# A change to a kernel

A Trainium2 kernel in Tile for eight cores. Each change is traced through the code before it is run; then its result is given, and at the end why.

## The inputs

From the reference program:

~~~python
kernel_name = 'mk_prb_d1_jaxref_r4_0c5936'
_drawn_inputs = setup_float32
def setup_float32(seed: int=0):
    np.random.seed(seed)
    _w = jnp.asarray
    def _L0_attn_setup():
        import jax, jax.numpy as jnp
        import numpy as np
        HIDDEN = 512
        KEY = 512
        EPS = 1e-05
        key = jax.random.key(0)
        k1, k2, k3 = jax.random.split(key, 3)
        B, S = (4, 512)
        x = jax.random.normal(k1, (B, S, HIDDEN), dtype=jnp.float32)
        bq = 1.0 / np.sqrt(HIDDEN)
        qkv = jax.random.uniform(k2, (HIDDEN, KEY * 3), minval=-bq, maxval=bq, dtype=jnp.float32)
        bo = 1.0 / np.sqrt(KEY)
        o_proj = jax.random.uniform(k3, (KEY, HIDDEN), minval=-bo, maxval=bo, dtype=jnp.float32)
        gamma = jnp.ones((HIDDEN,), dtype=jnp.float32)
        beta = jnp.zeros((HIDDEN,), dtype=jnp.float32)
        return {'x': x, 'qkv': qkv, 'o_proj': o_proj, 'gamma': gamma, 'beta': beta}
    _L0_attn_in = _L0_attn_setup()
    def _L0_ffn_setup():
        import jax, jax.numpy as jnp
        import numpy as np
        def _sparsify_2to4(h):
            B, S, I = h.shape
            g = h.reshape(B, S, I // 4, 4)
            a = jnp.abs(g)
            _, idx = jax.lax.top_k(a, 2)
            pos = jnp.arange(4)
            mask = (pos == idx[..., 0:1]) | (pos == idx[..., 1:2])
            return (g * mask.astype(g.dtype)).reshape(B, S, I)
        key = jax.random.key(0)
        k1, k2, k3, k4 = jax.random.split(key, 4)
        B, S, H, I = (4, 512, 512, 2048)
        x = jax.random.normal(k1, (B, S, H), dtype=jnp.float32)
        w_gate = jax.random.normal(k2, (H, I), dtype=jnp.float32) / np.sqrt(H)
        w_up = jax.random.normal(k3, (H, I), dtype=jnp.float32) / np.sqrt(H)
        w_down = jax.random.normal(k4, (I, H), dtype=jnp.float32) / np.sqrt(I)
        return {'x': x, 'w_gate': w_gate, 'w_up': w_up, 'w_down': w_down}
    _L0_ffn_in = _L0_ffn_setup()
    _d = {'L0_attn_x': _L0_attn_in['x'], 'L0_attn_qkv': _L0_attn_in['qkv'], 'L0_attn_o_proj': _L0_attn_in['o_proj'], 'L0_attn_gamma': _L0_attn_in['gamma'], 'L0_attn_beta': _L0_attn_in['beta'], 'L0_ffn_w_gate': _L0_ffn_in['w_gate'], 'L0_ffn_w_up': _L0_ffn_in['w_up'], 'L0_ffn_w_down': _L0_ffn_in['w_down']}
    _x0 = _d['L0_attn_x']
    _d['L0_attn_x'] = jax.random.normal(jax.random.fold_in(jax.random.key(0), 1), (1, 2048, 512), dtype=_x0.dtype)
    del _x0
    return _d
def setup_float32(seed=0):
    import zlib
    import numpy as np
    out = dict(_drawn_inputs(seed))
    spreads = {'L0_attn_gamma': (1.0, 0.6), 'L0_attn_beta': (0.0, 0.526)}
    factors = {'L0_attn_qkv': 3.124, 'L0_attn_o_proj': 2.993}
    for name, (base, spread) in spreads.items():
        noise = np.random.default_rng([zlib.crc32(name.encode()), seed]).standard_normal(out[name].shape)
        drawn = base * np.exp(spread * noise) if base else spread * noise
        out[name] = jnp.asarray(drawn.astype(out[name].dtype))
    for name, factor in factors.items():
        out[name] = (out[name] * factor).astype(out[name].dtype)
    return out
def setup_inputs():
    return {k: jnp.asarray(v).astype(jnp.bfloat16) for k, v in setup_float32(0).items()}
~~~

## The kernel

This version passes the check below.

~~~python
from concourse import mybir
import concourse.bass as bass
from concourse.libnrt import PhysicalAddress
from concourse.replica_groups import get_dma_mask_from_physical, logical_to_physical_core_id
F32 = mybir.dt.float32
BF16 = mybir.dt.bfloat16
I32 = mybir.dt.int32
ALU = mybir.AluOpType
ACTF = mybir.ActivationFunctionType
ENG = mybir.EngineType
AX = mybir.AxisListType
C = 8
R = 256
H = 512
KC = H // 128
NB = 16
ENGINES = 8
EPS = 1e-5
NEG = -1e30
SCALE = 1.0 / (512.0 ** 0.5)
BANKS = [[0], [1], [2], [3, 5], [4, 6, 7]]
PIECES = [[(0, 256), (256, 512)], [(0, 256), (256, 448), (448, 512)]]
def input_shard_spec():
    return {"L0_attn_o_proj": (None, "hbm")}
def kernel(tc, ins, outs):
    nc = tc.nc
    x = ins["L0_attn_x"].rearrange("a (r c) h -> (a c) r h", c=C)
    qkv, wo = ins["L0_attn_qkv"], ins["L0_attn_o_proj"]
    gam, bet = ins["L0_attn_gamma"], ins["L0_attn_beta"]
    w_gate, w_up, w_down = ins["L0_ffn_w_gate"], ins["L0_ffn_w_up"], ins["L0_ffn_w_down"]
    out = outs[0].rearrange("a (t r c) h -> (a t) r c h", t=2, c=C)
    with (
        tc.sbuf_pool(name="once", bufs=1) as P,
        tc.sbuf_pool(name="work", bufs=2) as W,
        tc.psum_pool(name="ps", bufs=5) as PS,
        tc.psum_pool(name="pf", bufs=3) as PF,
    ):
        walls = [P.tile([128, C, 256], BF16, name=n) for n in ("wall_a", "wall_v")]
        zT_all = [
            P.tile([128, C, 16, KC, 8], BF16, name="zT_all0"),
            P.tile([128, C, KC, 128], BF16, name="zT_all1"),
        ]
        z_all = [P.tile([128, 8, H], BF16, name=f"z_all{t}") for t in range(2)]
        o_tiles = [[P.tile([128, C, 256], BF16, name=f"o_all{t}{n}") for n in range(2)] for t in range(2)]
        rows = P.tile([128, 2, H], BF16, name="rows")
        gb = P.tile([128, 128], BF16, name="gb")
        wg = [P.tile([128, KC, 512], BF16, name=f"wg{g}") for g in range(4)]
        wu = [P.tile([128, KC, 512], BF16, name=f"wu{g}") for g in range(4)]
        wd = [P.tile([128, 4, H], BF16, name=f"wd{g}") for g in range(4)]
        def load_w(eng, tiles, w, g, k0=0, k1=KC):
            return eng.dma_start(
                out=tiles[g][:, k0:k1, :],
                in_=w[k0 * 128:k1 * 128, g * 512:(g + 1) * 512].rearrange("(k p) i -> p k i", p=128),
            )
        xt = P.tile([128, 2, H], BF16, name="xt")
        wqv = P.tile([128, 2, 512], BF16, name="wqv")
        wk = P.tile([128, 2, 512], BF16, name="wk")
        wos = P.tile([128, KC, 256], BF16, name="wos")
        def load_gu(g):
            return load_w(nc.sync, wg, w_gate, g), load_w(nc.sync, wu, w_up, g)
        def load_d(g):
            return nc.sync.dma_start(out=wd[g][:], in_=w_down[g * 512:(g + 1) * 512, :].rearrange("(p e) h -> p e h", e=4))
        def hold(inst, producer, why):
            tc.add_manual_dep(
                inst.ins, producer.ins.name,
                mybir.DependencyInfo(mybir.DependencyClass.Sync, mybir.DependencyReason.DATA), reason=why,
            )
        groups = [list(range(C))]
        with (
            tc.collective(
                replica_groups=groups,
                shared_outs=[v[:] for v in walls + zT_all + z_all] + [v[:] for w in o_tiles for v in w],
                sems=7 + len(PIECES[0]) + len(PIECES[1]),
            ) as cc,
            tc.manual_schedule(engines={ENG.PE, ENG.SP, ENG.Pool, ENG.DVE, ENG.Activation}),
        ):
            for arm in tc.SwitchCoreId([ENG.SP], n=128):
                me = arm.logical % C
                hb, half = me // 2, me % 2
                for t in range(2):
                    nc.sync.dma_start(out=xt[:, t, :], in_=x[me, t * 128:(t + 1) * 128, :])
                nc.sync.dma_start(out=wqv[:, 0, :], in_=qkv[hb * 128:(hb + 1) * 128, 0:512])
                for a in range(2):
                    lo = half * 256 + a * 128
                    nc.sync.dma_start(out=wk[:, a, :], in_=qkv[lo:lo + 128, 512:1024])
                    load_w(nc.sync, wg, w_gate, 0, 2 * a, 2 * a + 2)
                nc.sync.dma_start(out=wqv[:, 1, :], in_=qkv[hb * 128:(hb + 1) * 128, 1024:1536])
            load_w(nc.sync, wu, w_up, 0)
            nc.gpsimd.memset(gb[:], 0.0)
            for i, v in enumerate((gam, bet)):
                nc.sync.dma_start(out=gb[4 * i:4 * i + 4, :], in_=v.rearrange("(k p) -> k p", k=KC))
            for i, v in enumerate((gam, bet)):
                nc.sync.dma_start(out=rows[:, i, :], in_=v.rearrange("(a h) -> a h", a=1).broadcast_to([128, H]))
            nc.sync.dma_start(
                out=wos[:],
                in_=wo.rearrange("(k p) o -> p k o", p=128),
            )
            load_w(nc.sync, wg, w_gate, 1)
            load_w(nc.sync, wu, w_up, 1)
            V, G = nc.vector, nc.gpsimd
            sent, o_sems = cc.sems[6], iter(cc.sems[7:])
            iw = P.tile([128, 128], F32, name="iw")
            ip = P.tile([128, 1], I32, name="ip")
            nc.gpsimd.iota(iw[:], pattern=[[1, 128]], base=0, channel_multiplier=0, allow_small_or_imprecise_dtypes=True)
            nc.gpsimd.iota(ip[:], pattern=[[0, 1]], base=0, channel_multiplier=1)
            ipa = P.tile([128, 1], I32, name="ipa")
            ipb = P.tile([128, 1], I32, name="ipb")
            ipf = P.tile([128, 1], F32, name="ipf")
            key = P.tile([128, 1], F32, name="key")
            keyb = P.tile([128, 1], F32, name="keyb")
            onesq = P.tile([128, 128], BF16, name="onesq")
            V.memset(onesq[:], 1.0)
            ramp = P.tile([128, 512], BF16, name="ramp")
            V.memset(ramp[:], 0.0)
            epsb = P.tile([128, 2], F32, name="epsb")
            V.memset(epsb[:, 0:1], EPS)
            V.memset(epsb[:, 1:2], EPS * EPS)
            ident = P.tile([128, 128], BF16, name="ident")
            V.tensor_copy(out=ipf[:], in_=ip[:])
            V.tensor_scalar(out=ident[:], in0=iw[:], scalar1=ipf[:], scalar2=None, op0=ALU.is_equal)
            V.tensor_scalar(out=ipa[:], in0=ip[:], scalar1=15, scalar2=3, op0=ALU.bitwise_and, op1=ALU.logical_shift_left)
            V.tensor_scalar(out=ipb[:], in0=ip[:], scalar1=4, scalar2=None, op0=ALU.logical_shift_right)
            G.tensor_copy(out=key[:], in_=ipa[:])
            G.tensor_copy(out=keyb[:], in_=ipb[:])
            G.tensor_tensor(out=key[:], in0=key[:], in1=keyb[:], op=ALU.add)
            mask8 = P.tile([128, 16, 8], BF16, name="mask8")
            G.tensor_scalar(
                out=mask8[:].rearrange("p t c -> p (t c)"), in0=iw[:], scalar1=key[:], scalar2=NEG, op0=ALU.is_lt, op1=ALU.mult
            )
            pidg = nc.gpsimd.partition_id()
            mask = P.tile([128, 2, 32], BF16, name="mask")
            nc.gpsimd.memset(mask[:, 0, 16:32], 0.0)
            nc.gpsimd.memset(mask[:, 1, 0:16], NEG)
            for j in range(2):
                nc.gpsimd.tensor_copy(
                    out=mask[:, j, 16 * j:16 * j + 16], in_=mask8[:, :, bass.ds(pidg, 1)].rearrange("p t c -> p (t c)")
                )
            stats = P.tile([128, 3, 6], F32, name="stats")
            mv = P.tile([128, 2, 2], F32, name="mv")
            sd = P.tile([128, 2], F32, name="sd")
            rs = P.tile([128, 4, 2], F32, name="rs")
            ratio = P.tile([128, 2], BF16, name="ratio")
            nmr = P.tile([128, 2], F32, name="nmr")
            y = P.tile([128, 2, H], BF16, name="y")
            xn = P.tile([128, 2, H], BF16, name="xn")
            resid = P.tile([128, 2, H], F32, name="resid")
            mean, var = mv[:, :, 0], mv[:, :, 1]
            def rstd(t, i, j):
                V.bn_aggr(out=mv[:, t, :], in_=stats[:, i:j, :])
                nc.scalar.activation(out=sd[:, t:t + 1], in_=var[:, t:t + 1], func=ACTF.Sqrt, bias=epsb[:, 0:1])
            def normalise(t):
                V.reciprocal(out=rs[:, 0, t:t + 1], in_=sd[:, t:t + 1])
                V.tensor_scalar(
                    out=xn[:, t, :], in0=xt[:, t, :], scalar1=mean[:, t:t + 1], scalar2=rs[:, 0, t:t + 1],
                    op0=ALU.subtract, op1=ALU.mult,
                )
            V.bn_stats(out=stats[:, 0, :], in_=xt[:, 0, :])
            rstd(0, 0, 1)
            V.bn_stats(out=stats[:, 1, :], in_=xt[:, 1, 0:256])
            normalise(0)
            V.bn_stats(out=stats[:, 2, :], in_=xt[:, 1, 256:512])
            def transpose4(src, evac, pool=PF, tag="pf"):
                ps = pool.tile([128, KC, 128], BF16, name=tag, tag=tag)
                for k in range(KC):
                    nc.tensor.transpose(ps[:, k, :], src(k), ident[:])
                evac(ps)
            wT = P.tile([128, 4, KC, 128], BF16, name="wT")
            def wt(i, src, evac):
                transpose4(lambda k: src[:, k * 128:(k + 1) * 128], lambda ps: evac(out=wT[:, i, :, :], in_=ps[:]), PS, "sc")
            idle = PS.tile([128, 512], F32, name="sc", tag="sc")
            for _ in range(6):
                nc.tensor.matmul(idle[:], onesq[:], ramp[:], start=True, stop=True)
            xnT = P.tile([128, KC, R], BF16, name="xnT")
            zT = [P.tile([128, 16, KC, 8], BF16, name="zT0"), P.tile([128, KC, 128], BF16, name="zT1")]
            zT_rows = [zT[0][:].rearrange("p r k b -> p k b r"), zT[1][:]]
            xqT = P.tile([128, KC, R], BF16, name="xqT")
            def rows_T(t, n):
                def evac(ps):
                    for k in range(0, KC, n):
                        V.tensor_copy(out=xnT[:, k:k + n, t * 128:(t + 1) * 128], in_=ps[:, k:k + n, :])
                transpose4(lambda k: xn[:, t, k * 128:(k + 1) * 128], evac)
            wt(0, wqv[:, 0, :], nc.scalar.copy)
            rstd(1, 1, 3)
            wt(1, wk[:, 0, :], nc.scalar.copy)
            nc.tensor.matmul(idle[:, 0:256], onesq[:], ramp[:, 0:256], start=True, stop=True)
            rows_T(0, 2)
            wt(2, wk[:, 1, :], nc.scalar.copy)
            normalise(1)
            nc.scalar.activation(out=rs[:, 2, :], in_=var, func=ACTF.Sqrt, bias=epsb[:, 1:2], scale=1.0 + EPS)
            warm = P.tile([128, 1], F32, name="warm")
            nc.scalar.activation(out=warm[:], in_=epsb[:, 0:1], func=ACTF.Silu)
            pa = PS.tile([128, 256], F32, name="sc", tag="sc")
            def query_slice():
                for a in range(2):
                    for k in range(KC):
                        nc.tensor.matmul(pa[:, a * 128:(a + 1) * 128], wT[:, 0, k, :], wT[:, 1 + a, k, :], start=k == 0, stop=k == KC - 1)
            hidden = {0: (P.tile([128, 4, R], BF16, name="h0"), W.tile([128, 4, R], BF16, name="a", tag="a"))}
            gates0 = [PF.tile([128, 2, R], F32, name="pf", tag="pf") for _ in range(2)]
            def gate0(k0, e2, r):
                for e in range(2):
                    for k in (k0, k0 + 1):
                        nc.tensor.matmul(
                            gates0[e2][:, e, r], wg[0][:, k, 2 * e2 + e::4], xnT[:, k, r],
                            start=(k, r.start, e) == (0, 0, 0), stop=k == KC - 1, skip_group_check=True,
                        )
            for k0, e2 in ((0, 0), (0, 1), (2, 0)):
                gate0(k0, e2, slice(0, 128))
            rows_T(1, 4)
            gate0(2, 1, slice(0, 128))
            query_slice()
            wt(3, wqv[:, 1, :], V.tensor_copy)
            for e2 in range(2):
                for k0 in (0, 2):
                    gate0(k0, e2, slice(128, R))
            V.reciprocal(out=rs[:, 2, :], in_=rs[:, 2, :])
            V.tensor_tensor(out=ratio[:], in0=sd[:], in1=rs[:, 2, :], op=ALU.mult)
            wmine = P.tile([128, 2, 256], BF16, name="wmine")
            def project(ps, w, e2):
                for e in range(2):
                    for k in range(KC):
                        nc.tensor.matmul(ps[:, e, :], w[:, k, 2 * e2 + e::4], xnT[:, k, :], start=k == 0, stop=k == KC - 1)
            def project_up(g, e2):
                pu = PS.tile([128, 2, R], F32, name="sc", tag="sc")
                project(pu, wu[g], e2)
                return pu
            def silu(pg):
                s = W.tile([128, 2, R], F32, name="s", tag="s")
                nc.scalar.activation(out=s[:], in_=pg[:], func=ACTF.Silu)
                return s
            up00 = project_up(0, 0)
            silus = [silu(v) for v in gates0]
            nc.scalar.copy(out=wmine[:, 0, :], in_=pa[:])
            ratios = P.tile([128, 2, 128], BF16, name="ratios")
            V.tensor_copy(out=ratios[:], in_=ratio[:, :, None].broadcast_to([128, 2, 128]))
            psr = PS.tile([128, R], F32, name="sc", tag="sc")
            for t in range(2):
                nc.tensor.matmul(psr[:, t * 128:(t + 1) * 128], ratios[:, t, :], ident[:], start=True, stop=True)
            ratioT = P.tile([128, R], BF16, name="ratioT")
            nc.scalar.copy(out=ratioT[:], in_=psr[:])
            psg = PS.tile([128, 2 * KC], F32, name="sc", tag="sc")
            nc.tensor.matmul(psg[:], gb[:], ident[:, 0:2 * KC], start=True, stop=True)
            gbc = P.tile([128, 2 * KC], F32, name="gbc")
            gsc = P.tile([128, KC], F32, name="gsc")
            for t in range(2):
                src, by = xnT[:, :, t * 128:(t + 1) * 128], ratioT[:, None, t * 128:(t + 1) * 128].broadcast_to([128, KC, 128])
                if t == 0:
                    src, by = (v.rearrange("p k (b r) -> p k b r", r=16) for v in (src, by))
                G.tensor_tensor(out=zT_rows[t], in0=src, in1=by, op=ALU.mult)
            V.tensor_copy(out=gbc[:], in_=psg[:])
            V.tensor_scalar(out=gsc[:], in0=gbc[:, 0:KC], scalar1=SCALE, scalar2=None, op0=ALU.mult)
            V.tensor_scalar(out=rs[:, 3, :], in0=rs[:, 0, :], scalar1=1.0, scalar2=None, op0=ALU.add)
            V.scalar_tensor_tensor(out=nmr[:], in0=mean, scalar=-1.0, in1=rs[:, 0, :], op0=ALU.mult, op1=ALU.mult)
            z = P.tile([128, 2, H], BF16, name="z")
            nm2 = P.tile([128, 2], F32, name="nm2")
            V.scalar_tensor_tensor(out=nm2[:], in0=mean, scalar=-1.0, in1=rs[:, 2, :], op0=ALU.mult, op1=ALU.mult)
            for t in range(2):
                nc.scalar.activation(out=z[:, t, :], in_=xt[:, t, :], func=ACTF.Identity, scale=rs[:, 2, t:t + 1], bias=nm2[:, t:t + 1])
            def second_norm(t):
                V.tensor_tensor(out=z[:, t, :], in0=z[:, t, :], in1=rows[:, 0, :], op=ALU.mult)
                V.tensor_tensor(out=y[:, t, :], in0=z[:, t, :], in1=rows[:, 1, :], op=ALU.add)
            def value_slice():
                ps = PS.tile([128, 256], F32, name="sc", tag="sc")
                for k in range(KC):
                    nc.tensor.matmul(ps[:], wT[:, 3, k, :], wos[:, k, :], start=k == 0, stop=k == KC - 1)
                nc.scalar.copy(out=wmine[:, 1, :], in_=ps[:])
            def exchange_weights(i):
                inc = cc.remote_dma_broadcast_einops(walls[i][:], wmine[:, i, :], remote_sem=cc.sems[i], repeat="R p f -> S p R f")
                cc.wait_inc(cc.sems[i], inc, acquire=[walls[i][:]])
            def exchange_keys(t):
                inc = cc.remote_dma_broadcast_einops(
                    zT_all[t][:].rearrange("p c r k b -> p c (r k b)" if t == 0 else "p c k r -> p c (k r)"),
                    zT[t][:].rearrange("p r k b -> p (r k b)" if t == 0 else "p k r -> p (k r)"),
                    remote_sem=cc.sems[2 + t], repeat="R p f -> S p R f",
                )
                cc.wait_inc(cc.sems[2 + t], inc, acquire=[zT_all[t][:]])
            def queries(t):
                for k in range(KC):
                    q = xqT[:, k, t * 128:(t + 1) * 128]
                    G.tensor_scalar(
                        out=q.rearrange("p (b r) -> p b r", r=16) if t == 0 else q, in0=zT_rows[t][:, k],
                        scalar1=gbc[:, k:k + 1], scalar2=gbc[:, KC + k:KC + k + 1], op0=ALU.mult, op1=ALU.add,
                    )
            hs = [P.tile([128, 4, R], BF16, name=f"hs{g}") for g in range(4)]
            marks, counts = {}, {}
            def gate(g, e2):
                if e2 == 0:
                    hidden[g] = (P.tile([128, 4, R], BF16, name=f"h{g}"), W.tile([128, 4, R], BF16, name="a", tag="a"))
                pg = PF.tile([128, 2, R], F32, name="pf", tag="pf")
                project(pg, wg[g], e2)
                return silu(pg)
            def up(g, e2, s, pu=None):
                if pu is None:
                    pu = project_up(g, e2)
                marks[g, e2] = V.tensor_tensor(out=hidden[g][0][:, 2 * e2:2 * e2 + 2, :], in0=s[:], in1=pu[:], op=ALU.mult)
            def gate_up(g, e2):
                up(g, e2, gate(g, e2))
            def magnitude(g, e2):
                h, a = hidden[g]
                nc.scalar.activation(out=a[:, 2 * e2:2 * e2 + 2, :], in_=h[:, 2 * e2:2 * e2 + 2, :], func=ACTF.Abs)
            def compare(g):
                _, a = hidden[g]
                c = W.tile([128, 6, R], BF16, name="c", tag="c")
                counts[g] = (c, W.tile([128, 4, R], BF16, name="t", tag="t"), W.tile([128, 4, R], BF16, name="n", tag="n"))
                V.tensor_tensor(out=c[:, 1:4, :], in0=a[:, 0:3, :], in1=a[:, 1:4, :], op=ALU.is_ge)
                yield
                V.tensor_tensor(out=c[:, 4:6, :], in0=a[:, 0:2, :], in1=a[:, 2:4, :], op=ALU.is_ge)
                yield
                V.tensor_tensor(out=c[:, 0, :], in0=a[:, 0, :], in1=a[:, 3, :], op=ALU.is_lt)
                yield
            def select(g, adds, engs):
                h, _ = hidden[g]
                c, t, n = counts[g]
                adds[0].tensor_tensor(out=t[:, 0:2, :], in0=c[:, 1:3, :], in1=c[:, 4:6, :], op=ALU.add)
                yield
                adds[1].tensor_tensor(out=t[:, 2:4, :], in0=c[:, 4:6, :], in1=c[:, 2:4, :], op=ALU.add)
                yield
                V.tensor_tensor(out=n[:, 0:2, :], in0=t[:, 0:2, :], in1=c[:, 0:2, :], op=ALU.is_gt)
                V.tensor_tensor(out=n[:, 2, :], in0=t[:, 2, :], in1=c[:, 3, :], op=ALU.is_le)
                V.tensor_tensor(out=n[:, 3, :], in0=t[:, 3, :], in1=c[:, 0, :], op=ALU.is_le)
                for e2, eng in enumerate(engs):
                    sl = slice(2 * e2, 2 * e2 + 2)
                    eng.tensor_tensor(out=hs[g][:, sl, :], in0=n[:, sl, :], in1=h[:, sl, :], op=ALU.mult)
                yield
            zK = P.tile([128, KC, 8, C, 16], BF16, name="zK")
            def block_keys(b, k):
                src = zT_all[0][:, :, :, k, b] if b < 8 else zK[:, k, b - 8, :, :]
                return src.rearrange("p c r -> p (c r)")
            def relay(ks, copy):
                for k in ks:
                    copy(out=zK[:, k, :, :, :], in_=zT_all[1][:, :, k, :].rearrange("p c (b r) -> p b c r", r=16))
            load_gu(2)
            load_gu(3)
            exchange_weights(0)
            for t in range(2):
                exchange_keys(t)
            for t in range(2):
                queries(t)
            up(0, 0, silus[0], up00)
            up(0, 1, silus[1])
            value_slice()
            for e2 in range(2):
                magnitude(0, e2)
            for t in range(2):
                second_norm(t)
            silus = [gate(1, e2) for e2 in range(2)]
            up(1, 0, silus[0])
            magnitude(1, 0)
            list(compare(0))
            up(1, 1, silus[1])
            magnitude(1, 1)
            hold(load_d(0), marks[1, 1], "weights behind the exchanges")
            load_d(1)
            list(select(0, (V, V), (G, G)))
            def exchange_values(t):
                inc = cc.remote_dma_broadcast_einops(
                    z_all[t][:],
                    y[:, t, :], remote_sem=cc.sems[4 + t], repeat="R (b t) h -> S (R t) b h", sizes={"b": 8, "t": 16},
                )
                cc.wait_inc(cc.sems[4 + t], inc, acquire=[z_all[t][:]])
            exchange_values(0)
            for t in range(2):
                G.tensor_scalar(
                    out=resid[:, t, :], in0=xt[:, t, :], scalar1=rs[:, 3, t:t + 1], scalar2=nmr[:, t:t + 1], op0=ALU.mult, op1=ALU.add
                )
            gate_up(2, 0)
            magnitude(2, 0)
            list(compare(1))
            gate_up(2, 1)
            hold(load_d(2), marks[2, 1], "weights between the exchanges")
            load_d(3)
            magnitude(2, 1)
            list(select(1, (V, V), (G, G)))
            exchange_weights(1)
            exchange_values(1)
            gate_up(3, 0)
            magnitude(3, 0)
            list(compare(2))
            gate_up(3, 1)
            relay((2,), G.tensor_copy)
            list(select(2, (V, V), (G, G)))
            qT = P.tile([128, KC, R], BF16, name="qT")
            for k2 in range(KC):
                pq = PS.tile([128, R], F32, name="sc", tag="sc")
                for k in range(KC):
                    nc.tensor.matmul(
                        pq[:], walls[0][:, 2 * k + k2 // 2, (k2 % 2) * 128:(k2 % 2) * 128 + 128], xqT[:, k, :],
                        start=k == 0, stop=k == KC - 1,
                    )
                nc.scalar.activation(out=qT[:, k2, :], in_=pq[:], func=ACTF.Copy, scale=gsc[:, k2:k2 + 1])
            magnitude(3, 1)
            relay((0, 3), nc.scalar.copy)
            relay((1,), V.tensor_copy)
            parts = compare(3)
            next(parts)
            nc.scalar.preload_act_table_set("natural_log_exp_and_others")
            mx2 = P.tile([128, 2, R], BF16, name="mx2")
            mx = P.tile([128, R], BF16, name="mx")
            rmax = P.tile([128, 2], F32, name="rmax")
            nmax = P.tile([128, 2, 128], BF16, name="nmax")
            pT = [P.tile([128, 512], BF16, name=f"pT{i}") for i in range(5)]
            psum2 = P.tile([128, NB // 2, R], BF16, name="psum2")
            pair, pexp, bank = {}, {}, {}
            for i, pairs in enumerate(BANKS):
                o = 0
                for m in pairs:
                    bank[m] = i, o
                    o += 2 * (R - 32 * m)
            sbank = {}
            def scores(m):
                i, o = bank[m]
                w = R - 32 * m
                if o == 0:
                    sbank[i] = PS.tile([128, 512], F32, name="sc", tag="sc")
                pair[m] = sbank[i][:, o:o + 2 * w].rearrange("p (j w) -> p j w", j=2)
                pexp[m] = pT[i][:, o:o + 2 * w].rearrange("p (j w) -> p j w", j=2)
                for k in range(KC):
                    for j in range(2):
                        b = 2 * m + j
                        nc.tensor.matmul(
                            pair[m][:, j, 16 * j:], block_keys(b, k), qT[:, k, 16 * b:],
                            start=k == 0 and o == 0 and j == 0, stop=False, skip_group_check=True,
                        )
                nc.tensor.matmul(pair[m][:, :, 0:32], ident[:], mask[:], start=False, stop=False, skip_group_check=True)
            def running_max(m):
                if m == 0:
                    V.tensor_copy(out=mx2[:], in_=pair[m])
                else:
                    V.tensor_tensor(out=mx2[:, :, 32 * m:], in0=pair[m], in1=mx2[:, :, 32 * m:], op=ALU.max)
            for i, pairs in enumerate(BANKS):
                for m in pairs:
                    scores(m)
                for m in pairs:
                    running_max(m)
                if i in (1, 2):
                    next(parts)
                if i == 2:
                    selected = select(3, (G, G), (G, G))
                    for _ in range(2):
                        next(selected)
            V.tensor_tensor(out=mx[:], in0=mx2[:, 0, :], in1=mx2[:, 1, :], op=ALU.max)
            acc = {}
            def columns(t, j):
                if (t, j) not in acc:
                    lo, hi = PIECES[t][j]
                    if t == 0:
                        full = PF.tile([128, H], F32, name="pf", tag="pf")
                        for i, (a, b) in enumerate(PIECES[0]):
                            acc[0, i] = [full[:, a:b], i == 0]
                    else:
                        acc[t, j] = [PS.tile([128, hi - lo], F32, name="sc", tag="sc")[:], True]
                ps, first = acc[t, j]
                acc[t, j][1] = False
                return ps, first
            def down(g, t, j, es=range(4)):
                lo, hi = PIECES[t][j]
                for e in es:
                    ps, first = columns(t, j)
                    nc.tensor.matmul(
                        ps, hs[g][:, e, t * 128:(t + 1) * 128], wd[g][:, e, lo:hi], start=first, stop=False, skip_group_check=True,
                    )
            uT = P.tile([128, KC, R], BF16, name="uT")
            def oproj(t, j, ks=range(KC)):
                lo, hi = PIECES[t][j]
                for k in ks:
                    nc.tensor.matmul(
                        columns(t, j)[0], uT[:, k, t * 128:(t + 1) * 128], walls[1][:, 2 * k + lo // 256, lo % 256:lo % 256 + hi - lo],
                        start=False, stop=False, skip_group_check=True,
                    )
            def pcols(b, t):
                lo, hi = max(16 * b, 128 * t), 128 * (t + 1)
                m, j = b // 2, b % 2
                return pexp[m][:, j, lo - 32 * m:hi - 32 * m], lo - 128 * t
            rinv = P.tile([128, 2, 128], F32, name="rinv")
            lnsum = P.tile([128, 2, 128], F32, name="lnsum")
            def row_sums(t):
                psb = sums[:, 256 + 128 * t:384 + 128 * t]
                if t == 0:
                    parts = [pcols(b, 0) for b in range(8)]
                else:
                    parts = [(psum2[:, m, max(32 * m, 128):256], max(32 * m - 128, 0)) for m in (0, 4, 6)]
                for i, (p, lo) in enumerate(parts):
                    nc.tensor.matmul(psb[:, lo:], onesq[:], p, start=False, stop=i == len(parts) - 1, skip_group_check=True)
                nc.scalar.activation(out=lnsum[:, t, :], in_=psb, func=ACTF.Ln)
                nc.scalar.activation(out=rinv[:, t, :], in_=lnsum[:, t, :], func=ACTF.Exp, scale=-1.0)
            def attend(t, pv, ks):
                blocks = [b for b in range(NB) if 16 * b < 128 * (t + 1)]
                for k in ks:
                    for b in blocks:
                        p, lo = pcols(b, t)
                        nc.tensor.matmul(
                            pv[:, k - ks[0], lo:], z_all[b // 8][:, b % 8, k * 128:(k + 1) * 128], p,
                            start=k == ks[0] and b == 0, stop=b == blocks[-1], skip_group_check=True,
                        )
            def values(t, pv, ks):
                for i in range(0, len(ks), 2):
                    n = min(2, len(ks) - i)
                    V.tensor_tensor(
                        out=uT[:, ks[i]:ks[i] + n, t * 128:(t + 1) * 128], in0=pv[:, i:i + n, :],
                        in1=rinv[:, t:t + 1, :].broadcast_to([128, n, 128]), op=ALU.mult,
                    )
            down(0, 0, 0)
            down(0, 0, 1)
            down(1, 0, 0)
            pm = PF.tile([128, 2, 128], BF16, name="pf", tag="pf")
            for t in range(2):
                nc.tensor.transpose(pm[:, t, :], mx[:, t * 128:(t + 1) * 128], ident[:])
            V.tensor_reduce(out=rmax[:], in_=pm[:], axis=AX.X, op=ALU.max)
            for t in range(2):
                V.tensor_scalar(
                    out=nmax[:, t, :], in0=rmax[:, t:t + 1].broadcast_to([128, 128]), scalar1=-1.0, scalar2=None, op0=ALU.mult
                )
            for _ in selected:
                pass
            down(1, 0, 1)
            sums = PF.tile([128, H], F32, name="pf", tag="pf")
            acc[1, 0] = [sums[:, 0:256], True]
            down(0, 1, 0)
            top = PF.tile([128, R], F32, name="pf", tag="pf")
            for t in range(2):
                nc.tensor.matmul(top[:, t * 128:(t + 1) * 128], nmax[:, t, :], ident[:], start=True, stop=True)
            tops = P.tile([128, R], BF16, name="tops")
            nc.scalar.copy(out=tops[:], in_=top[:])
            def part(m, t):
                return (max(128 - 32 * m, 0), R - 32 * m) if t else (0, 128 - 32 * m)
            def exp_tile(t, ms):
                for m in ms:
                    lo, hi = part(m, t)
                    V.tensor_tensor(
                        out=pair[m][:, :, lo:hi], in0=pair[m][:, :, lo:hi],
                        in1=tops[:, None, 32 * m + lo:32 * m + hi].broadcast_to([128, 2, hi - lo]), op=ALU.add,
                    )
                for m in ms:
                    lo, hi = part(m, t)
                    if m < 4 or m == 5:
                        nc.scalar.activation(out=pexp[m][:, :, lo:hi], in_=pair[m][:, :, lo:hi], func=ACTF.Exp)
                    elif m == 7:
                        nc.scalar.activation(out=pT[4][:, 0:448], in_=sbank[4][:, 0:448], func=ACTF.Exp)
            for m in range(4):
                exp_tile(0, (m,))
            down(1, 1, 0)
            for j in range(2):
                down(2, 0, j)
            for m in range(2):
                exp_tile(1, (m,))
            down(2, 1, 0, (0, 1))
            row_sums(0)
            exp_tile(1, (2,))
            pv = PF.tile([128, KC, 128], F32, name="pf", tag="pf")
            attend(0, pv, (0, 1, 2, 3))
            exp_tile(1, (3, 5))
            values(0, pv, (0, 1, 2, 3))
            exp_tile(1, (4, 6, 7))
            def sum_pairs(eng, ms):
                for m in ms:
                    lo = max(128 - 32 * m, 0)
                    eng.tensor_tensor(out=psum2[:, m, 32 * m + lo:], in0=pexp[m][:, 0, lo:], in1=pexp[m][:, 1, lo:], op=ALU.add)
            def sum_more(eng, m, step, lo):
                eng.tensor_tensor(out=psum2[:, m, lo:], in0=psum2[:, m, lo:], in1=psum2[:, m + step, lo:], op=ALU.add)
            sum_pairs(G, (0, 1, 2))
            sum_more(G, 0, 1, 128)
            def gather_route(arm):
                rank = arm.logical % C
                to = PhysicalAddress.from_phys(logical_to_physical_core_id(arm.logical - rank))
                engines = [i for i in range(16) if get_dma_mask_from_physical(arm.pa.phys, to.phys) >> i & 1]
                return rank, to, sum(1 << i for i in engines[:ENGINES])
            def send(t, j):
                lo, hi = PIECES[t][j]
                n = lo // 256
                omine = P.tile([128, hi - lo], BF16, name=f"omine{t}{j}")
                V.tensor_tensor(out=omine[:], in0=columns(t, j)[0], in1=resid[:, t, lo:hi], op=ALU.add)
                o, s = o_tiles[t][n], next(o_sems)
                part = o[:, :, lo - 256 * n:hi - 256 * n]
                for arm in tc.SwitchCoreId([ENG.Pool, ENG.SP], n=128):
                    me, to, mask = gather_route(arm)
                    cc.remote_dma(
                        part[:, me, :], omine[:], remote_sem=s, local_sem=sent,
                        pid=to.pnc, routing_id=to.rid, dma_engine_mask=mask,
                    )
                    cc.wait_inc(
                        sent, ENGINES, acquire_for_writing=[omine[:]], block_collective=(t, hi) == (1, H),
                    )
                    if me == 0:
                        cc.wait_inc(s, C * ENGINES, acquire=[part])
                        if hi % 256 == 0:
                            nc.sync.dma_start(out=out[t, :, :, 256 * n:hi], in_=o[:])
            for j in range(2):
                down(3, 0, j)
            for j in range(2):
                oproj(0, j)
                send(0, j)
                if j == 0:
                    down(2, 1, 0, (2, 3))
                    down(3, 1, 0)
                    sum_pairs(G, (3, 5))
                    sum_more(G, 2, 1, 128)
                    sum_more(G, 0, 2, 128)
            sum_pairs(V, (4, 6, 7))
            sum_more(V, 4, 1, 160)
            sum_more(V, 6, 1, 224)
            for ks in ((0, 1), (2,), (3,)):
                pv = PS.tile([128, len(ks), 128], F32, name="sc", tag="sc")
                attend(1, pv, ks)
                if ks[0] == 0:
                    row_sums(1)
                values(1, pv, ks)
            oproj(1, 0, (0, 1, 2))
            down(0, 1, 1, (0, 1))
            oproj(1, 0, (3,))
            send(1, 0)
            for j in range(1, len(PIECES[1])):
                for g in range(4):
                    down(g, 1, j, (2, 3) if (g, j) == (0, 1) else range(4))
                oproj(1, j)
                send(1, j)
~~~

## The check

Each version is built for the chip and then run in the instruction-level simulator with its race detector on. The run must end, and the outputs must be finite and agree with the reference within bounds. A version can fail by a data race, a semaphore race, a deadlock, NaN or inf, wrong values, a read of memory that it has not written, or a refusal by the build. The simulator fills memory that was never written with NaN and refuses most reads of bytes that still belong to an earlier tile. Tile gives a tile its slot at its first write; tiles of one tag take their slots in the order in which the code first writes them, while other ready work may be reordered; a deadlock over slots is found when the kernel is built. The race detector takes semaphore waits and drains, with what follows from them, as order. Queue order serves between TensorE's matmuls and transposes, except in the row-tile case below; on another engine it does not order a compute instruction's write after an earlier compute instruction's read, whatever the distance. It also counts as data races, when nothing orders them, two engines on one PSUM bank and 32-partition quadrant, reads included; two matmuls from different row tiles of one tiling mode into one bank and quadrant; and two Pool instructions in which different Q7 cores both read or both write the same 16 partitions, the cores being counted from each operand's start partition. A wait on an engine's compute instruction covers its earlier compute instructions. Most reads of SBUF or PSUM bytes last written under another tensor's name are refused, padding included.

## Change 1, to the kernel above

~~~diff
--- before.py
+++ after.py
@@ -19,6 +19,7 @@
 NEG = -1e30
 SCALE = 1.0 / (512.0 ** 0.5)
 BANKS = [[0], [1], [2], [3, 5], [4, 6, 7]]
+MASK_V = (0, 1, 2)
 PIECES = [[(0, 256), (256, 512)], [(0, 256), (256, 448), (448, 512)]]
 def input_shard_spec():
     return {"L0_attn_o_proj": (None, "hbm")}
@@ -398,6 +399,7 @@
             rmax = P.tile([128, 2], F32, name="rmax")
             nmax = P.tile([128, 2, 128], BF16, name="nmax")
             pT = [P.tile([128, 512], BF16, name=f"pT{i}") for i in range(5)]
+            psum0 = P.tile([128, 4, 128], BF16, name="psum0")
             psum2 = P.tile([128, NB // 2, R], BF16, name="psum2")
             pair, pexp, bank = {}, {}, {}
             for i, pairs in enumerate(BANKS):
@@ -416,12 +418,16 @@
                 for k in range(KC):
                     for j in range(2):
                         b = 2 * m + j
+                        c = 0 if k == 0 and m in MASK_V else 16 * j
                         nc.tensor.matmul(
-                            pair[m][:, j, 16 * j:], block_keys(b, k), qT[:, k, 16 * b:],
+                            pair[m][:, j, c:], block_keys(b, k), qT[:, k, 32 * m + c:],
                             start=k == 0 and o == 0 and j == 0, stop=False, skip_group_check=True,
                         )
-                nc.tensor.matmul(pair[m][:, :, 0:32], ident[:], mask[:], start=False, stop=False, skip_group_check=True)
+                if m not in MASK_V:
+                    nc.tensor.matmul(pair[m][:, :, 0:32], ident[:], mask[:], start=False, stop=False, skip_group_check=True)
             def running_max(m):
+                if m in MASK_V:
+                    V.tensor_tensor(out=pair[m][:, :, 0:32], in0=pair[m][:, :, 0:32], in1=mask[:], op=ALU.add)
                 if m == 0:
                     V.tensor_copy(out=mx2[:], in_=pair[m])
                 else:
@@ -475,21 +481,22 @@
             def row_sums(t):
                 psb = sums[:, 256 + 128 * t:384 + 128 * t]
                 if t == 0:
-                    parts = [pcols(b, 0) for b in range(8)]
+                    parts = [(psum0[:, m, 32 * m:], 32 * m) for m in (0, 2)]
                 else:
                     parts = [(psum2[:, m, max(32 * m, 128):256], max(32 * m - 128, 0)) for m in (0, 4, 6)]
                 for i, (p, lo) in enumerate(parts):
                     nc.tensor.matmul(psb[:, lo:], onesq[:], p, start=False, stop=i == len(parts) - 1, skip_group_check=True)
                 nc.scalar.activation(out=lnsum[:, t, :], in_=psb, func=ACTF.Ln)
                 nc.scalar.activation(out=rinv[:, t, :], in_=lnsum[:, t, :], func=ACTF.Exp, scale=-1.0)
-            def attend(t, pv, ks):
+            def attend(t, pv, ks, first=True):
                 blocks = [b for b in range(NB) if 16 * b < 128 * (t + 1)]
+                k0 = ks[0] if first else 0
                 for k in ks:
                     for b in blocks:
                         p, lo = pcols(b, t)
                         nc.tensor.matmul(
-                            pv[:, k - ks[0], lo:], z_all[b // 8][:, b % 8, k * 128:(k + 1) * 128], p,
-                            start=k == ks[0] and b == 0, stop=b == blocks[-1], skip_group_check=True,
+                            pv[:, k - k0, lo:], z_all[b // 8][:, b % 8, k * 128:(k + 1) * 128], p,
+                            start=first and k == ks[0] and b == 0, stop=b == blocks[-1], skip_group_check=True,
                         )
             def values(t, pv, ks):
                 for i in range(0, len(ks), 2):
@@ -543,10 +550,18 @@
             for m in range(2):
                 exp_tile(1, (m,))
             down(2, 1, 0, (0, 1))
+            for m in range(4):
+                V.tensor_tensor(
+                    out=psum0[:, m, 32 * m:], in0=pexp[m][:, 0, 0:128 - 32 * m], in1=pexp[m][:, 1, 0:128 - 32 * m], op=ALU.add
+                )
+            for m in (0, 2):
+                lo = 32 * m + 32
+                V.tensor_tensor(out=psum0[:, m, lo:], in0=psum0[:, m, lo:], in1=psum0[:, m + 1, lo:], op=ALU.add)
+            pv = PF.tile([128, KC, 128], F32, name="pf", tag="pf")
+            attend(0, pv, (0, 1, 2))
             row_sums(0)
+            attend(0, pv, (3,), first=False)
             exp_tile(1, (2,))
-            pv = PF.tile([128, KC, 128], F32, name="pf", tag="pf")
-            attend(0, pv, (0, 1, 2, 3))
             exp_tile(1, (3, 5))
             values(0, pv, (0, 1, 2, 3))
             exp_tile(1, (4, 6, 7))
~~~

### Trace

1. Hunks in order.
 - `MASK_V = (0, 1, 2)`: a constant that names three score pairs.
 - `psum0`: a new SBUF tile [128, 4, 128] BF16, 1 KiB per partition, in pool `once`.
 - `scores`: for m in 0..2 the k == 0 matmul starts at column c = 0 for both j, with rhs `qT[:, k, 32 * m + c:]`; the mask matmul is dropped for those m.
 - `running_max`: a VectorE add of `mask` into `pair[m][:, :, 0:32]` in PSUM, tag "sc".
 - `row_sums(0)`: two matmuls from `psum0` instead of eight from `pexp`.
 - `attend`: a `first` argument, with k0 and start depending on it.
 - Main sequence: six VectorE adds into `psum0`; `pv` (tag "pf") and `attend` for k 0..2 move before `row_sums(0)`, k = 3 follows it, then `exp_tile(1, (2,))`.

2. Score shapes. For m = 0, w = 256 and `pair[0]` is [128, 2, 256], filling bank 0. With k = 0, j = 1: c = 0, output `pair[0][:, 1, 0:]` is 256 columns, rhs `qT[:, 0, 0:]` is 256. With k = 1, j = 1: c = 16, output 240, rhs `qT[:, 1, 16:]` is 240. For m = 2: w = 192, j = 1, k = 0: output 192, rhs `qT[:, 0, 64:]` 192. For m not in MASK_V, c = 16j and 32m + 16j = 16b, the former expression. Shapes agree throughout.

3. Are the written bits right? `start` is true at k = 0, o = 0, j = 0. For m = 0 that matmul clears the bank's bits and writes columns 0..255; j = 1, k = 0 finds clear bits on columns 256..511 and overwrites. Later k accumulate. Columns j = 1, 0:16 thus hold only the k = 0 partial product. Formerly those columns were first written by the mask matmul. They are now finite and written, which closes the unwritten-read question for the `pair[m]` reads.

4. Are the values in those 16 columns masked? Mask j = 1 columns 0:16 are NEG = -1e30 and columns 16:32 carry the core's causal mask; j = 0 has causal mask in 0:16 and zero in 16:32. The partial product plus -1e30 rounds to about -1e30 in fp32. Exp after adding `tops` gives 0. The same value followed before from the mask alone, so the result agrees.

5. The VectorE add: `out=pair[m][:, :, 0:32]`, in0 the same PSUM slice, in1 `mask` in SBUF, BF16. One PSUM input only; output F32, a 4-byte write. The two inputs start at partition 0. In-place with identical patterns has the same element read then written, and fp32 with PSUM has no 2-port mode. `mask` is written on Pool by memsets and `tensor_copy`; Tile supplies the cross-engine wait. Shape [128, 2, 32] matches in both.

6. Does TensorE write the bank again afterwards? For i = 0, 1, 2, banks hold one pair each: `BANKS = [[0], [1], [2], ...]`. All `scores(m)` for the bank precede `running_max(m)`. No later matmul goes to banks 0..2 while these pairs live, so the VectorE write is not followed by an accumulation. For the shared banks with m in 3..7, the mask matmul stays. The next access to `pair[0]` is the following `tensor_copy`, a same-engine read after write, which Tile tracks by the tile's access history.

7. Are the final scores used by exp after the mask add? `exp_tile` reads `pair[m]` in place; pair[0..2] now contain the masked data, and VectorE wrote it earlier. Both parts: t = 0 covers 0..128-32m, t = 1 the rest; the masked columns 0:32 lie in t = 0 for all m ≤ 2. Correct.

8. `psum0` loop. m = 0: out `psum0[:, 0, 0:]` 128 columns from `pexp[0][:, 0, 0:128]` and `[:, 1, 0:128]`. m = 3: out `psum0[:, 3, 96:]` 32, inputs 0:32. These inputs are written by `exp_tile(0, (m,))` for m in range(4), all earlier in program order. `part(m, 0)` is (0, 128 - 32m), precisely the range. pexp[m][:, 1, 0:16] is exp of the masked entries, 0, and written because the exp covers both j from lo. For m = 3, the mask matmul still covers it. All reads are of written bytes.

9. Folding. m = 0: lo = 32, `psum0[:, 0, 32:] += psum0[:, 1, 32:]`; psum0[1] is written from 32. m = 2: lo = 96, adds `psum0[:, 3, 96:]`, written from 96. The in-place patterns coincide. Then `row_sums(0)` uses `(psum0[:, 0, 0:], 0)` and `(psum0[:, 2, 64:], 64)`: output `psb[:, 64:]` 64 columns, rhs 64. Columns 64..127 get pairs 0, 1, 2, 3; columns 32..63 get 0, 1. Formerly block b covered columns 16b on; block 1 omitted 0..15, which are zeros here. The sums agree, with BF16 rounding of pair sums, the precision that t = 1 already takes through `psum2`.

10. Low-precision accumulation: the adds are `tensor_tensor` into BF16, the same kind as `sum_pairs`, not a reduction. Two BF16 SBUF inputs, all from partition 0: legal.

11. The start bits for `sums`. `acc[1, 0]` is columns 0:256 of `sums`; `down(0, 1, 0)` starts with start=True, clearing the bank. `row_sums(0)` writes columns 256:384 with start False. First matmul covers all 128 columns (overwrite, bits clear), second accumulates at 64 on. The ordering of `down(2, 1, 0, (0, 1))` before is unchanged.

12. The moved `pv` and its slot. Tag "pf" has 3 buffers. Live ones at that point: `full` (acc 0), `sums`, and the third last held by `top`, which follows `pm`. Before `pv`, `top` is read by `nc.scalar.copy(out=tops[:], in_=top[:])`, earlier in order. `pv` first written in `attend`, now before `row_sums(0)`; no "pf" tile lies between, so the sequence of first writes is unchanged. No cyclic wait: `attend(0, ...)` needs `z_all[0]` and `pexp`, neither depending on row_sums.

13. `attend(0, pv, (0, 1, 2))`: k0 = 0, start at k = 0, b = 0 only, output `pv[:, 0, 0:]`. pv is [128, 4, 128] F32 = 2 KiB, one bank. The k = 1, b = 0 write to columns 128..255 finds clear bits. Then `attend(0, pv, (3,), first=False)`: k0 = 0, output `pv[:, 3, lo:]`, start False at every b; b = 0 covers columns 384..511, with bits clear, overwriting. Correct. For the t = 1 calls, first is True, so k0 = ks[0] and the old expression returns.

14. Could a bank collision arise between `row_sums(0)`'s Ln read of `sums` and TensorE? Ln on ScalarE reads `psb` in the `sums` bank. The next TensorE write to `sums` is `down(2, 1, 0, (2, 3))` much later; Tile serialises by bank within a tensor. The k = 3 attend writes `pv`, another bank. `values(0)` on VectorE waits for `pv` and for `rinv`.

15. Does an order inversion under `manual_schedule` cause deadlock? Engines PE, SP, Pool, DVE and Activation issue in program order. The `psum0` adds sit on DVE after `exp_tile(1, (m,))` for m = 0, 1, whose DVE adds depend on earlier work only. They need Activation's exp for t = 0, queued before. PE's `row_sums(0)` waits on DVE; DVE waits on ACT; ACT's wait on DVE adds of `exp_tile(1, 0..1)` precedes. `exp_tile(1, (2,))` comes after on both. No cycle.

16. Space: `psum0` adds 1 KiB per partition. Summing the pool `once` roughly in KiB: walls 8, zT_all 16, z_all 16, o_tiles 16, rows 2, wg/wu/wd 48, xt/wqv/wk/wos 8, wT 4, xnT/zT/xqT 6, h and hs 16, y/xn/z 6, resid 4, zK 8, qT 2, pT 5, psum2 4, rinv and lnsum 2, and about 12 more of small tiles; about 183. Pool `work`: a, t, n at 2 and c at 3, s at 2, doubled is 22. About 205 against roughly 208 usable, so bytes matter.

17. In bytes. walls 8192; zT_all 16384; z_all 16384; o_tiles 16384; rows 2048; gb 256; wg, wu, wd 49152; xt 2048, wqv 2048, wk 2048, wos 2048: running 116992. iw 512, onesq 256, ramp 1024, ident 256, mask8 256, mask 128, small statistics tiles padded to 32 B or so about 700: 120124. wT 4096, xnT 2048, zT 2048, xqT 2048, y 2048, xn 2048, resid 4096, z 2048: 140604. wmine 1024, ratios 512, ratioT 512: 142652. h0..h3 8192, hs 8192: 159036. zK 8192, qT 2048, mx2 1024, mx 512, nmax 512, pT 5120, psum2 4096: 180540. rinv, lnsum 2048, tops 512, uT 2048, omine 512 + 512 + 512 + 384 + 128 = 2048: 187196. psum0 1024: 188220. `work`: 2 × (2048 × 4 + 3072) = 22528, total 210748. Against about 208 KiB, about 2,100 bytes remain. Step 16's rough figure is replaced by this one; the tile fits.

18. Weighing. The riskiest new access is the VectorE mask add onto `pair[m]` columns 0:32, in particular the j = 1 first 16 columns; it is closed by `c = 0 if k == 0 and m in MASK_V`, which writes them, and by the one-pair banks, which leave no accumulation after it. The narrowest margin is SBUF space, which the byte count closes with about 2 KiB left. The forecast is that the version passes.

Verdict before the run: it passes the check (chance of passing: 88 in 100).

### Result

The version passed the check.

## Why change 1 passed

A near version read memory that it had not written, or went out of bounds:

~~~text
concourse.bass_interp.WorkerFailure: Worker process crashed during simulation: 1 (exit code 1), 2 (exit code 1), 3 (exit code 1), 4 (exit code 1), 6 (exit code 1), 7 (exit code 1), 8 (exit code 1)
Worker 1 raised RuntimeError: Attempt to read data for psum tensor sc_1643 (id: 32) accessed memory that's potentially conflicting with
- sc_1580 (line 223, id: 27)
(The other workers' errors are in this exception's `raised`, and on stderr.)
~~~

From that version to this one:

~~~diff
--- before.py
+++ after.py
@@ -20,4 +20,5 @@
 SCALE = 1.0 / (512.0 ** 0.5)
 BANKS = [[0], [1], [2], [3, 5], [4, 6, 7]]
+MASK_V = (0, 1, 2)
 PIECES = [[(0, 256), (256, 512)], [(0, 256), (256, 448), (448, 512)]]
 def input_shard_spec():
@@ -418,12 +419,13 @@
                     for j in range(2):
                         b = 2 * m + j
+                        c = 0 if k == 0 and m in MASK_V else 16 * j
                         nc.tensor.matmul(
-                            pair[m][:, j, 16 * j:], block_keys(b, k), qT[:, k, 16 * b:],
+                            pair[m][:, j, c:], block_keys(b, k), qT[:, k, 32 * m + c:],
                             start=k == 0 and o == 0 and j == 0, stop=False, skip_group_check=True,
                         )
-                if m > 2:
+                if m not in MASK_V:
                     nc.tensor.matmul(pair[m][:, :, 0:32], ident[:], mask[:], start=False, stop=False, skip_group_check=True)
             def running_max(m):
-                if m <= 2:
+                if m in MASK_V:
                     V.tensor_tensor(out=pair[m][:, :, 0:32], in0=pair[m][:, :, 0:32], in1=mask[:], op=ALU.add)
                 if m == 0:
~~~

The weak place is `V.tensor_tensor(out=pair[m][:, :, 0:32], in0=pair[m][:, :, 0:32], in1=mask[:], op=ALU.add)`, which reads columns 0:16 of the j = 1 half. The score matmuls of block 2m + 1 start at `16 * j`, so by themselves they leave those 16 columns untouched. In the kernel before the change, the mask matmul over `pair[m][:, :, 0:32]` wrote them.

For m = 0, 1, 2 that matmul is gone. `c = 0 if k == 0 and m in MASK_V else 16 * j` replaces its coverage: the k = 0 product of j = 1 spans all w columns, with w = 256, 224 and 192, from `qT[:, k, 32 * m + c:]`. Only the first j = 0 matmul starts, so the bits there are clear and the product overwrites, as the Trainium skill's PSUM page states. NEG then swamps the partial product.

The near version kept `16 * j` for every k, with the add already on VectorE. Its message names psum tensor `sc_1643` conflicting with `sc_1580`: the "sc" slot still held an earlier tile's bytes. The instruction is not named, but the two versions behave differently only through `c`, so the fault lies in those 16 columns, and the mask add is the first instruction in the code to read them. The deciding rule, that bytes last written under another tensor are refused, comes from the check and the message.

The trace in hindsight. The forecast was right. Step 3 decided it: j = 1 columns 0:16 receive the k = 0 product, so the add reads written bytes. Step 4 shows why the partial product is harmless.

One detail of step 9 is false: pair 3 starts at column 96, so columns 64..95 get pairs 0, 1 and 2 only, and columns 96..127 get all four. The sums still agree with the former blocks. Re-adding the entries of step 17 gives 188220 bytes in `once`, 22528 in `work`, 210748 in all, about 2,100 below the limit of about 208 KiB. Step 17's "about 700" for the small tiles is an estimate; with each padded to 32 bytes the count is 640. Step 15 rests on program order under `manual_schedule`, which is not printed as a definition.

The pass settles the doubts about space, slot order of `pv` and deadlock for this build. It says nothing about the chip.

To carry over. When a mask matmul over a PSUM region becomes an in-place VectorE add, check that the remaining matmuls write every column the add reads, counting those that only the removed matmul covered.
